# A change to a kernel

A Trainium2 kernel in raw Bass. Each change is traced through the code before it is run; then its result is given, and at the end why.

## The inputs

From the reference program:

~~~python
kernel_name = 'mk_decoder_preln_d1_seqx_r8_3a9c43'
~~~

The reference program's inputs, by name, type and shape:

~~~text
x: float32 [16, 128, 256]
ctx_2048: float32 [16, 128, 256]
L0_attn_Wq: float32 [256, 256]
L0_attn_Wk: float32 [256, 64]
L0_attn_Wv: float32 [256, 64]
L0_attn_Wo: float32 [256, 256]
L0_attn_head_scales: float32 [8]
L0_xattn_time_decay: float32 [256]
L0_xattn_time_first: float32 [256]
L0_ffn_w_gate: float32 [1024, 256]
L0_ffn_w_up: float32 [1024, 256]
L0_ffn_w_down: float32 [256, 1024]
~~~

## The kernel

This version passes the check below. Parts that the changes do not touch are left out, as marked.

~~~python
from contextlib import ExitStack
import numpy as np
import concourse.bass as bass
from concourse import mybir
F32 = mybir.dt.float32
F32R = mybir.dt.float32r
BF16 = mybir.dt.bfloat16
ALU = mybir.AluOpType
ACT = mybir.ActivationFunctionType
AX = mybir.AxisListType
P = 128
NB = 16
C = 256
KC = C // P
H, KVH, DH = 8, 2, 32
REP = H // KVH
NQK = H + KVH
QKW = NQK * DH
PW = QKW + KVH * DH
# ... lines 20 to 24 left out
SCALE = float(DH) ** -0.5
NEG = -1e9
ROUND = 1.5 * 2.0 ** 23
NP = NB // 2
TOK = 2 * P
T1 = P + 1
# ... lines 31 to 33 left out
def need(eng, sem, count):
    if count <= 0:
        return
    eng.wait_ge(sem, count)
def spread(ap, axis, n):
    ap = ap.unsqueeze(axis)
    shape = list(ap.shape)
    shape[axis] = n
    return ap.broadcast_to(shape)
# ... lines 43 to 60 left out
def decoder_layer(nc, t, out):
    with ExitStack() as ctx:
        def sb(name, shape, dt=F32):
            return ctx.enter_context(nc.sbuf_tensor(name, shape, dt))
        def two(name, shape, dt=F32):
            return [sb(f"{name}{p}", shape, dt) for p in range(2)]
        def sem(name):
            return ctx.enter_context(nc.semaphore(name))
        bank = [ctx.enter_context(nc.psum_tensor(f"bank{i}", [P, 512], F32)) for i in range(2)]
        wide = ctx.enter_context(nc.psum_tensor("wide", [P, 3, 1024], F32))
        x_res = sb("x_res", [P, NB, C])
# ... lines 72 to 76 left out
        ident = sb("ident", [P, P])
        ident_r = sb("ident_r", [P, P], F32R)
        ident_b = sb("ident_b", [P, P], BF16)
        mask_ts = sb("mask_ts", [P, 4 * P], BF16)
        mask_st = sb("mask_st", [P, 4 * P], BF16)
        diag_mask = sb("diag_mask", [104, H * P])
        pick_neg = sb("pick_neg", [40, H * P], F32R)
# ... lines 84 to 113 left out
        s_cst = sem("s_cst")
# ... lines 115 to 127 left out
        with ExitStack() as ph:
            def sa(name, shape, dt=F32):
                return [ph.enter_context(nc.sbuf_tensor(f"{name}{p}", shape, dt)) for p in range(2)]
# ... lines 131 to 136 left out
            xn = sa("a_xn", [P, C])
# ... lines 138 to 140 left out
            qk = sa("a_qk", [P, QKW])
            split_q = sa("a_split_q", [P, H * 2 * DH], F32R)
            split_k = sa("a_split_k", [P, 2 * KVH * 4 * DH], F32R)
            qkT = sa("a_qkT", [P, 1024], F32R)
            g_diag = sa("a_g_diag", [104, H * P], F32R)
            e_s = sa("a_e_s", [P, H * P])
            e_g = sa("a_e_g", [P, H * P])
# ... lines 148 to 152 left out
            rstd = ph.enter_context(nc.sbuf_tensor("a_rstd", [P, NB], F32))
            dq = sa("a_dq", [P, 4 * H * 3])
            proj_d = sa("a_proj_d", [P, 128])
            proj_v = [a[:, :].rearrange("t (a s y) -> t a s y", a=2, s=2)[:, :, :, 0:H] for a in proj_d]
            dir_hl = sa("a_dir_hl", [P, 192], F32R)
            mx = sa("a_mx", [P, H])
            m_row = sa("a_m_row", [40, P], F32R)
            row_sb = sa("a_row_sb", [40, 3 * P])
            g_row = [r[:, P:2 * P] for r in row_sb]
            k_row = [r[:, 2 * P:3 * P] for r in row_sb]
            stack = sa("a_stack", [104, 2, P], F32R)
            cmax = sa("a_cmax", [40, P])
            gm = sa("a_gm", [72, P])
# ... lines 166 to 172 left out
            bmv = sa("b_mv", [P, 2])
            bve = sa("b_ve", [P, 1])
            brstd = sa("b_rstd", [P, 1])
            bxn = sa("b_xn", [P, C])
            e_in = sa("b_e_in", [P, KC * T1])
            ev_in = sa("b_ev_in", [P, KC * T1])
            e_now = sa("b_e_now", [P, KC * P])
            ev_now = sa("b_ev_now", [P, KC * P])
            sum_e = sa("b_sum_e", [P, KC * T1])
            sum_ev = sa("b_sum_ev", [P, KC * T1])
            num = sa("b_num", [P, KC * P])
            dnm = sa("b_dnm", [P, KC * P])
            lnb = sa("b_ln", [P, KC * P])
            invb = sa("b_inv", [P, KC * P])
            y = sa("b_y", [P, KC * P])
            seg = lambda a, n: a[:, :].rearrange("c (s t) -> c s t", s=KC, t=n)
            lnd = sa("a_lnd", [P, REP * P])
            inv = sa("a_inv", [P, REP * P])
            att = sa("a_att", [P, REP * P])
            scores = wide[:, 0, :]
            scoresT = wide[:, 1, :]
            geo = wide[:, 2, :]
            rows = scores[:, 0:5 * P]
            turn, pj = bank[0], bank[1]
            pv_num, pv_den = bank[0], bank[1]
            wo_o = bank[1][:, 0:C]
# ... lines 199 to 205 stand in the diff
        c_xn = two("c_xn", [P, 2, C])
        x3T = two("c_x3T", [P, KC * TOK])
        qm = two("c_qm", [P, 2 * C])
        qb = two("c_qb", [P, 2 * C], BF16)
        dg = two("c_dg", [P, TOK])
# ... lines 211 to 234 left out
        h_both = [[sb(f"c_h_{n}{p}", [P, FB, TOK], F32R) for n in ("hi", "lo")] for p in range(2)]
# ... lines 236 to 249 left out
        with ExitStack() as ph:
# ... lines 251 to 253 left out
            def diagonal(p):
                cut = lambda a: a[:, :].rearrange("r (h t) -> r h t", h=H)
                return cut(g_diag[p]), spread(stack[p][:, 0, :].bitcast(F32), 1, H), cut(diag_mask)
# ... lines 257 to 310 left out
                    nc.gpsimd.tensor_tensor(c_rstd[p][:, :], c_ve[p][:, :], neg_half[:, 0:2], ALU.pow).then_inc(D["rstd"], 1)
# ... lines 312 to 325 left out
                        nc.gpsimd.tensor_tensor(qk[p][:, :], rot_c[p][:, :], rot_s[p][:, :], ALU.add).then_inc(A["qk"], 1)
# ... lines 327 to 340 left out
                        nc.gpsimd.tensor_tensor(seg(ev_now[p], P), seg(e_now[p], P), v, ALU.mult).then_inc(B["evn"], 1)
# ... lines 342 to 351 left out
                        nc.gpsimd.tensor_tensor(brstd[p][:, :], bve[p][:, :], neg_half[:, 0:1], ALU.pow).then_inc(B["rstd"], 1)
# ... lines 353 to 379 left out
            def _(act):
                nc.scalar.preload_act_table_set("natural_log_exp_and_others")
                act.wait_ge(s_init, 19)
                def ternary(n):
                    act.wait_ge(s_wq, 3)
                    raw = w_raw_all[:, bass.ts(n, PIECE)]
                    nc.scalar.activation(raw, raw, ACT.Identity, scale=w_inv[:, bass.ds(n, 1)],
                                         bias=round_c[:, :]).then_inc(s_rnd, 1)
                    act.wait_ge(s_rnd, n + 1)
                    nc.scalar.activation(w_tern_all[:, bass.ts(n, PIECE)], raw, ACT.Sign,
                                         bias=unround_c[:, :]).then_inc(s_tern, 1)
# ... lines 391 to 400 left out
                def scale2(u, p, i):
                    need(act, D["qs2"], 2 * u + i + 1)
                    need(act, D["t2"], 2 * (u - 1) + i + 1)
                    nc.scalar.activation(qm2[i][:, :], wide[:, 1 + i, :], ACT.Identity,
                                         scale=qs2[p][:, i:i + 1], bias=round_c[:, :]).then_inc(D["qm2"], 1)
# ... lines 406 to 409 left out
                def normed(u, p):
# ... lines 411 to 414 left out
                    for i in range(2):
                        nc.scalar.activation(c_xn[p][:, i, :], x_res[:, 2 * u + i, :], ACT.Identity,
                                             scale=c_rstd[p][:, i:i + 1], bias=shift[p][:, i:i + 1]).then_inc(D["xn"], 1)
# ... lines 418 to 421 left out
                def rounded(u, p):
                    need(act, D["qs"], u + 1)
                    need(act, D["qb"], u - 1)
                    for i in range(2):
                        nc.scalar.activation(qm[p][:, i * C:(i + 1) * C], hx[u][:, i * C:(i + 1) * C], ACT.Identity,
                                             scale=qs[p][:, i:i + 1], bias=round_c[:, :]).then_inc(D["qm"], 1)
# ... lines 428 to 430 left out
                def channels(u, p):
                    need(act, D["ts"], u + 1)
                    need(act, D["u"], 4 * (u - 1))
                    nc.scalar.copy(q_T[p][:, :], turn_q[u]).then_inc(D["qT"], 1)
                    need(act, D["z"], 4 * (u - 1))
                    nc.scalar.copy(s_row[p][:, :], turn_s[u]).then_inc(D["srow"], 1)
                def decays(u, p):
                    if u == 0:
                        act.wait_ge(s_grd, 4 + KC)
                    need(act, B["kt"], u + 1)
                    need(act, B["se"], u - 1)
                    need(act, B["ev"], u - 1)
                    need(act, B["dnm"], u - 1)
                    need(act, B["evn"], u - 1)
                    for k in range(KC):
                        nc.scalar.activation(seg(e_in[p], T1)[:, k, 1:T1], kt[:, k * P:k * P + P], ACT.Exp,
                                             bias=guard_n[:, k:k + 1]).then_inc(B["e"], 1)
# ... lines 448 to 459 stand in the diff
                        need(act, A["geo"], u - 1)
                        need(act, A["gd"], u - 1)
                        nc.scalar.copy(row_sb[p][:, :], rows[0:40, 0:3 * P]).then_inc(A["grow"], 1)
                        nc.scalar.copy(stack[p][0:64, :, :], rows[0:64, 3 * P:5 * P].rearrange("r (a t) -> r a t", a=2)).then_inc(A["stk"], 1)
                        need(act, A["grow"], u + 1)
                        need(act, A["nm"], u - 1)
                        nc.scalar.copy(m_row[p][0:8, :], row_sb[p][0:8, 0:P]).then_inc(A["mrow"], 1)
                        need(act, A["v"], u + 1)
                        need(act, A["pn"], u - 1)
                        nc.scalar.copy(v_now[p][:, :], v_in[p][:, :]).then_inc(A["vn"], 1)
                    if f is not None:
                        u, p = f
                        need(act, A["rot"], 3 * (u + 1))
                        if u == 4:
                            act.wait_ge(s_wq, 1)
                        need(act, A["vn"], u - 1)
# ... lines 476 to 494 stand in the diff
                        need(act, A["inv"], u - 1)
                        nc.scalar.activation(lnd[p][:, :], pv_den[:, :], ACT.Ln).then_inc(A["ln"], 1)
                        need(act, A["ln"], u + 1)
                        need(act, A["att"], u - 1)
# ... lines 499 to 521 stand in the diff
                            nc.scalar.copy(parts(dir_hl[p], c, step), proj_v[p][:, :, 0, :]).then_inc(A["hl"], 1)
                        if u == 2:
                            act.wait_ge(s_dld, 2 * 16)
                            nc.scalar.activation(decay_w[:, :], decay_in[:, :], ACT.Exp).then_inc(s_dcy, 1)
                            act.wait_ge(s_dcy, 1)
                            nc.scalar.activation(decay_e[:, :], decay_w[:, :], ACT.Exp, scale=-1.0).then_inc(s_dcy, 1)
                        if 1 <= u <= 3:
                            n = u - 1
                            act.wait_ge(s_ffld[n], 16)
                            if n:
# ... lines 532 to 539 stand in the diff
                    if f is not None:
                        normed(*f)
                    if m is not None:
                        silu(*m, 1)
                    if m is not None:
# ... lines 545 to 583 left out
            def _(pe):
                pe.wait_ge(s_init, 19)
                pe.wait_ge(s_idn, 16)
                def gate_up(u, p, j):
# ... lines 588 to 591 left out
                    for w, dst, s_free, s_done in ((w_tern[0], gate, "z", "g"), (w_tern[1], up, "h", "u")):
                        need(pe, D[s_free], 4 * u + j)
                        for m in range(2):
                            blk = j + FQ * m
                            for k in range(KC):
                                mm = nc.tensor.matmul(dst[:, m * TOK:(m + 1) * TOK],
# ... lines 598 to 600 left out
                def hadamard(u, p, i, half):
# ... lines 602 to 606 left out
                    for j in (2 * half, 2 * half + 1):
                        for m in range(2):
                            for part, a in enumerate((h_hi, h_lo)):
                                mm = nc.tensor.matmul(wide[:, 1 + i, m * 512:(m + 1) * 512],
# ... lines 611 to 614 left out
                def turn2(u, p, i):
                    need(pe, D["qm2"], 2 * u + i + 1)
                    for k in range(FB):
                        mm = nc.tensor.transpose(wide[:, 1 + i, k * P:k * P + P], qm2[i][:, k * P:k * P + P], ident[:, :])
                    mm.then_inc(D["t2"], 1)
                def project_down(u, p, i):
                    need(pe, D["q2T"], 2 * u + i + 1)
                    for k in range(FB):
                        mm = nc.tensor.matmul(down[i], q2T[i][:, k * P:k * P + P], w_tern[2][:, k * C:(k + 1) * C],
                                              start=(k == 0), stop=(k == FB - 1))
                    mm.then_inc(D["dn"], 1)
                def turn_x(u, p):
                    need(pe, D["xn"], 2 * (u + 1))
                    need(pe, D["srow"], u)
                    need(pe, A["att"], NB - 2 if u == 0 else NB)
                    for k in range(KC):
                        for i in range(2):
                            at = (2 * k + i) * P
                            mm = nc.tensor.transpose(c_turn[:, at:at + P], c_xn[p][:, i, k * P:k * P + P], ident[:, :])
                    mm.then_inc(D["t"], 1)
                def transformed(u, p):
# ... lines 636 to 644 left out
                    for i in range(2):
                        for k in range(KC):
                            mm = nc.tensor.matmul(hx[u][:, i * C:(i + 1) * C], x3T[p][:, (2 * k + i) * P:(2 * k + i + 1) * P],
# ... lines 648 to 658 left out
                def idle_work(dst, n):
                    for _ in range(n):
                        nc.tensor.matmul(dst[:, 0:P], ones[:, :], ones[:, :], start=True, stop=True)
                def context_out(u, p):
# ... lines 663 to 669 left out
                    for k in range(KC):
                        mm = nc.tensor.transpose(yt[:, k * P:k * P + P], y[p][:, k * P:k * P + P], ident[:, :])
                    mm.then_inc(B["yt"], 1)
                def keys(u, p):
                    need(pe, B["xn"], u + 1)
                    need(pe, A["eg"], upto(u + 2, NB))
                    need(pe, B["en"], KC * u)
# ... lines 677 to 683 stand in the diff
                        for half in range(2):
                            nc.tensor.matmul(scores[:, half * 512:half * 512 + 512], ident_b[:, :], mask_ts[:, :],
                                             start=True, stop=True)
                        for part in range(2):
                            for j in range(H // 2):
                                for half in range(2):
                                    r, g = slice(64 * half, 64 * half + 64), j // (REP // 2)
                                    col = half * 512 + j * P
                                    kc = 512 + (part * KVH + g) * P
                                    mm = nc.tensor.matmul(scores[:, col:col + P], qkT[p][r, j * P:j * P + P],
# ... lines 694 to 734 stand in the diff
                            pe.wait_ge(s_wld, 3 * 16)
                        need(pe, A["xT"], u + 1)
                        need(pe, A["x1"], u - 2)
                        need(pe, B["x2"], u - 4)
# ... lines 739 to 742 left out
                            nc.tensor.matmul(bank[1][:, PW:PW + 3], ones[:, :], w_abs[:, :], start=True, stop=True)
                        for k in range(KC):
                            mm = nc.tensor.matmul(pj[:, 0:PW], xT[p][:, k * P:k * P + P], w_qkv[:, k, :],
                                                  start=(k == 0), stop=(k == KC - 1))
# ... lines 747 to 762 stand in the diff
                        need(pe, A["eg"], u + 1)
                        need(pe, A["vn"], u + 1)
                        if f is not None:
                            need(pe, A["v"], f[0] + 1)
                            if u == 2:
                                pe.wait_ge(s_wq, 1)
                        need(pe, A["att"], u)
                        need(pe, A["x1"], u)
                        need(pe, B["x2"], u - 2)
                        for den in (True, False):
                            for q in range(2 * KVH):
                                g = q % KVH
                                e = (e_s, e_g)[q // KVH][p][:, :].rearrange("s (i n) -> s i n", i=2)
                                lhs = ones[:, 0:DH] if den else v_now[p][:, g * DH:g * DH + DH]
# ... lines 777 to 800 stand in the diff
                            pe.wait_ge(s_wox, REP)
                        need(pe, A["att"], u + 1)
                        need(pe, A["ln"], u + 1)
                        for i in range(REP):
# ... lines 805 to 822 stand in the diff
                        context_out(*d)
                def feed(f, m, h, b):
                    done = NP if f is None else f[0]
                    if m is not None:
# ... lines 827 to 868 left out
            def _(dve):
# ... lines 870 to 909 left out
                def hidden(u, p, j):
# ... lines 911 to 918 left out
                    lo, hi = hh[j % 2][:, 0:TOK], hh[j % 2][:, TOK:2 * TOK]
# ... lines 920 to 951 left out
                def pair_stats(u, p):
# ... lines 953 to 965 left out
                    nc.vector.tensor_tensor(c_ve[p][:, :], c_mv[p][:, :, 1], c_ve[p][:, :], ALU.add).then_inc(D["ve"], 1)
                def pair_scale(u, p):
# ... lines 968 to 978 left out
                    nc.vector.tensor_scalar(qs[p][:, :], rcp[p][:, :], 127.0, None, ALU.mult).then_inc(D["qs"], 1)
                    need(dve, D["dg"], u - 1)
                    need(dve, D["fac"], u - 1)
                    nc.vector.tensor_scalar(rs[p][:, :], amc[p][:, :], 1.0 / 127.0, None, ALU.mult).then_inc(D["rs"], 1)
                    need(dve, D["rs"], u + 1)
                    nc.vector.tensor_scalar(fac[:, bass.ts(u, 2)], rs[p][:, :], w_scale[:, 1:2], None, ALU.mult).then_inc(D["fac"], 1)
                def context_now(u, p):
                    need(dve, B["num"], u + 1)
                    need(dve, B["inv"], u + 1)
                    need(dve, B["yt"], u)
                    nc.vector.tensor_tensor(y[p][:, :], num[p][:, :], invb[p][:, :], ALU.mult).then_inc(B["y"], 1)
                def context_add(u, p):
                    need(dve, B["yt"], u + 1)
# ... lines 992 to 1009 stand in the diff
                        need(dve, B["dnm"], u)
                        nc.vector.tensor_tensor_scan(sum_e[p][:, :], decay[:, :], e_in[p][:, :], 0.0,
                                                     ALU.mult, ALU.add).then_inc(B["se"], 1)
                        need(dve, B["ev"], u + 1)
# ... lines 1014 to 1028 stand in the diff
                        need(dve, A["qk"], u - 1)
                        nc.vector.tensor_tensor(rot_c[p][:, :], pj[:, 0:QKW], cos_t[:, :], ALU.mult).then_inc(A["rot"], 1)
                        half = lambda a: a.rearrange("t (h s d) -> t h s d", h=NQK, s=2)
                        for s in range(2):
                            nc.vector.tensor_tensor(half(rot_s[p][:, :])[:, :, s, :], half(pj[:, 0:QKW])[:, :, 1 - s, :],
                                                    half(sin_t[:, :])[:, :, s, :], ALU.mult).then_inc(A["rot"], 1)
# ... lines 1035 to 1040 stand in the diff
                        nc.vector.tensor_tensor(ra[p][:, :], g_row[p][0:8, :], cmax[p][0:8, :], ALU.mult).then_inc(A["rab"], 1)
                        nc.vector.tensor_tensor(rb[p][:, :], g_row[p][32:40, :], cmax[p][32:40, :], ALU.mult).then_inc(A["rab"], 1)
                        need(dve, A["rab"], 2 * (u + 1))
                        need(dve, A["ghl"], 2 * (u - 1))
                        nc.vector.tensor_tensor(gm[p][64:72, :], ra[p][:, :], rb[p][:, :], ALU.max).then_inc(A["gm"], 1)
                        need(dve, A["gm"], u + 1)
                        need(dve, A["gd"], u - 1)
                        nc.vector.tensor_copy(stack[p][64:72, 0, :], gm[p][64:72, :]).then_inc(A["ghl"], 1)
# ... lines 1049 to 1064 stand in the diff
                        need(dve, A["tq"], u - 1)
                        qv = split_q[p][:, :].rearrange("t (h s d) -> t h s d", h=H, s=2)
                        nc.vector.tensor_tensor(
                            qv[:, :, 1, :], qk[p][:, 0:H * DH].rearrange("t (h d) -> t h d", h=H),
                            qv[:, :, 0, :].bitcast(F32), ALU.subtract).then_inc(A["lo"], 1)
                        kv = split_k[p][:, :].rearrange("t (s g r d) -> t s g r d", s=2, g=KVH, r=4)
# ... lines 1071 to 1088 stand in the diff
                        need(dve, A["dir"], u - 1)
                        qv = qk[p][:, :].rearrange("t (h d) -> t h d", h=NQK)
                        signed = dirs[:, :].rearrange("t (s h d) -> t s h d", s=2, h=H)
                        dv = dq[p][:, :].rearrange("t (a s h d) -> t a s h d", a=2, s=2, h=H)
                        nc.vector.tensor_tensor(dv[:, 0], spread(qv[:, 0:H, 0:3], 1, 2), signed, ALU.mult).then_inc(A["dq"], 1)
                        for g in range(KVH):
                            r = slice(g * REP, (g + 1) * REP)
                            nc.vector.tensor_tensor(dv[:, 1, :, r, :], spread(spread(qv[:, H + g, 0:3], 1, REP), 1, 2),
                                                    signed[:, :, r, :], ALU.mult).then_inc(A["dq"], 1)
# ... lines 1098 to 1100 left out
                        nc.vector.tensor_reduce(proj_v[p], dv, AX.X, ALU.add).then_inc(A["dir"], 1)
                    if e is not None and e[0] == 2:
                        dve.wait_ge(s_wold, 4 * KVH * 16)
                        nc.vector.tensor_scalar(head_mix[0:64, :], hs_in[0:64, :], -1.0, 1.0, ALU.mult, ALU.add).then_inc(s_mix, 1)
                        nc.vector.tensor_copy(head_mix[64:P, :], hs_in[64:P, :]).then_inc(s_mix, 1)
                        dve.wait_ge(s_mix, 2)
                        for i, h in enumerate((0, 2, 1, 3)):
                            nc.vector.tensor_scalar(w_o[:, i, :], w_o_raw[:, h, :], head_mix[:, h:h + 1], None,
                                                    ALU.mult).then_inc(s_wox, 1)
# ... lines 1110 to 1118 left out
                    if e is not None:
                        u, p = e
                        need(dve, A["t1"], u - 1)
                        if u % 4 == 0:
                            dve.wait_ge(A["rstd"], u // 4 + 1)
                        nc.vector.tensor_scalar(xn[p][:, :], x_res[:, u, :], mv[:, u, 0:1], rstd[:, bass.ds(u, 1)],
                                                ALU.subtract, ALU.mult).then_inc(A["xn"], 1)
                    if e is not None and e[0] == 0:
                        dve.wait_ge(s_idn, 16)
                        dve.wait_ge(s_cld, 7 * 16)
                        nc.vector.tensor_copy(ident_r[:, :], ident[:, :]).then_inc(s_cst, 1)
                        nc.vector.tensor_copy(ident_b[:, :], ident[:, :]).then_inc(s_cst, 1)
                        nc.vector.tensor_copy(pick_neg[:, :], pick_f[:, :]).then_inc(s_cst, 1)
                    if e is not None and e[0] == 9:
# ... lines 1133 to 1139 stand in the diff
                        need(dve, B["yt"], u - 1)
                        nc.vector.tensor_tensor(x_res[:, u, :], x_res[:, u, :], wo_o, ALU.add).then_inc(A["x1"], 1)
                    if e is not None and e[0] == 3:
                        dve.wait_ge(s_dld, 2 * 16)
# ... lines 1144 to 1146 left out
                        nc.vector.tensor_scalar(guard_n[:, :], guard[:, :], -1.0, None, ALU.mult).then_inc(s_grd, 1)
                        nc.vector.tensor_tensor(first_g[:, :], first_in[:, :], guard[:, :], ALU.subtract).then_inc(s_grd, 1)
                        dve.wait_ge(s_dcy, 2)
                        for k in range(KC):
# ... lines 1151 to 1158 stand in the diff
                        need(dve, B["mv"], u - 1)
                        need(dve, B["carry"], u - 1)
                        nc.vector.memset(carry[p][:, :], 0.0).then_inc(B["carry"], 1)
                        nc.vector.bn_stats(bst6[p][:, :], x_res[:, u, :]).then_inc(B["st6"], 1)
                        need(dve, B["rstd"], u - 1)
                        need(dve, B["xn"], u - 1)
                        need(dve, B["st6"], u + 1)
                        nc.vector.memset(bve[p][:, :], LN_EPS).then_inc(B["eps"], 1)
                        nc.vector.bn_aggr(bmv[p][:, :], bst6[p][:, :]).then_inc(B["mv"], 1)
                        need(dve, B["eps"], u + 1)
                        need(dve, B["mv"], u + 1)
                        nc.vector.tensor_tensor(bve[p][:, :], bmv[p][:, 1:2], bve[p][:, :], ALU.add).then_inc(B["ve"], 1)
# ... lines 1171 to 1212 left out
def constants():
    pos = np.arange(P, dtype=np.float32)[:, None]
    inv = (1.0 / np.float32(10000.0) ** (np.arange(0, DH, 2, dtype=np.float32) / np.float32(DH))).astype(np.float32)
# ... lines 1216 to 1239 left out
        "mask_st": np.tile(np.where(tri[:, None] > tri[None, :], NEG, 0.0), (1, REP)).astype(bf),
# ... lines 1241 to 1268 left out
~~~

## The check

Each version is built for the chip and then run in the instruction-level simulator with its race detector on. The run must end, and the outputs must be finite and agree with the reference within bounds. A version can fail by a data race, a semaphore race, a deadlock, NaN or inf, wrong values, a read of memory that it has not written, or a refusal by the build. The simulator fills memory that was never written with NaN and refuses most reads of bytes that still belong to an earlier tile.

## Change 1, to the kernel above

~~~diff
--- before.py
+++ after.py
@@ -199,7 +199,7 @@
             kt = wide[:, 2, 0:C]
             yt = bank[1][:, C:2 * C]
             names = ("st6 mv ve rstd xn t1 xT proj rot qk v hi lo dq dir tq qT s mx rows mrow grow stk hl cmx ghl "
-                     "rab gm gd nm es geo eg pd pn vn ln inv att wo x1").split()
+                     "rab gm gd sT nm es geo eg pd pn vn ln inv att wo x1").split()
             A = {n: sem(f"sa_{n}") for n in names}
             names = "carry st6 eps mv ve rstd xn kt e en ev evn se sev num dnm ln inv y yt x2".split()
             B = {n: sem(f"sb_{n}") for n in names}
@@ -448,12 +448,25 @@
                     for k in range(KC):
                         nc.scalar.activation(seg(e_now[p], P)[:, k, 1:P], kt[:, k * P + 1:k * P + P], ACT.Exp,
                                              bias=first_g[:, k:k + 1]).then_inc(B["en"], 1)
+                def geometric_weights(u, p):
+                    need(act, A["geo"], u + 1)
+                    need(act, A["pn"], u - 1)
+                    nc.scalar.activation(e_g[p][:, :], geo[:, :], ACT.Exp).then_inc(A["eg"], 1)
                 def body(f, m, b, c, d):
+                    if m is not None:
+                        u, p = m
+                        need(act, A["tq"], u + 1)
+                        need(act, A["nm"], u - 1)
+                        nc.scalar.copy(qkT[p][:, :], scores[:, :]).then_inc(A["qT"], 1)
                     if f is not None:
                         u, p = f
                         need(act, A["t1"], u + 1)
                         need(act, A["proj"], u - 1)
                         nc.scalar.copy(xT[p][:, :], turn[:, 0:C]).then_inc(A["xT"], 1)
+                    if b is not None and b[0] < NB - 1:
+                        geometric_weights(*b)
+                    if m is not None and m[0] >= 4:
+                        ternary(m[0] - 4)
                     if m is not None:
                         u, p = m
                         need(act, A["rows"], u + 1)
@@ -476,19 +489,14 @@
                         nc.scalar.copy(v_in[p][:, :], pj[:, QKW:PW]).then_inc(A["v"], 1)
                     if c is not None and m is not None:
                         decays(*c)
-                    if f is not None:
-                        u, p = f
-                        need(act, A["qk"], u + 1)
-                        need(act, A["tq"], u - 1)
-                        nc.scalar.copy(split_q[p][:, :].rearrange("t (h s d) -> t h s d", h=H, s=2)[:, :, 0, :],
-                                       qk[p][:, 0:H * DH].rearrange("t (h d) -> t h d", h=H)).then_inc(A["hi"], 1)
-                        nc.scalar.copy(split_k[p][:, 0:512 // 2].rearrange("t (g r d) -> t g r d", g=KVH, r=4),
-                                       spread(qk[p][:, H * DH:QKW].rearrange("t (g d) -> t g d", g=KVH), 2, 4)).then_inc(A["hi"], 1)
-                    if m is not None:
-                        u, p = m
-                        need(act, A["nm"], u + 1)
-                        need(act, A["pn"], u - 1)
-                        nc.scalar.activation(e_s[p][:, :], scoresT[:, :], ACT.Exp, scale=SCALE).then_inc(A["es"], 1)
+                    if d is not None:
+                        u, p = d
+                        need(act, B["dnm"], u + 1)
+                        need(act, B["inv"], u - 1)
+                        nc.scalar.activation(lnb[p][:, :], dnm[p][:, :], ACT.Ln).then_inc(B["ln"], 1)
+                        need(act, B["ln"], u + 1)
+                        need(act, B["y"], u - 1)
+                        nc.scalar.activation(invb[p][:, :], lnb[p][:, :], ACT.Exp, scale=-1.0).then_inc(B["inv"], 1)
                     if b is not None:
                         u, p = b
                         need(act, A["pd"], u + 1)
@@ -499,23 +507,23 @@
                         nc.scalar.activation(inv[p][:, :], lnd[p][:, :], ACT.Exp, scale=-1.0).then_inc(A["inv"], 1)
                     if c is not None and m is None:
                         decays(*c)
+                    if f is not None:
+                        u, p = f
+                        need(act, A["qk"], u + 1)
+                        need(act, A["tq"], u - 1)
+                        nc.scalar.copy(split_q[p][:, :].rearrange("t (h s d) -> t h s d", h=H, s=2)[:, :, 0, :],
+                                       qk[p][:, 0:H * DH].rearrange("t (h d) -> t h d", h=H)).then_inc(A["hi"], 1)
+                        nc.scalar.copy(split_k[p][:, 0:512 // 2].rearrange("t (g r d) -> t g r d", g=KVH, r=4),
+                                       spread(qk[p][:, H * DH:QKW].rearrange("t (g d) -> t g d", g=KVH), 2, 4)).then_inc(A["hi"], 1)
                     if m is not None:
                         u, p = m
-                        need(act, A["geo"], u + 1)
-                        nc.scalar.activation(e_g[p][:, :], geo[:, :], ACT.Exp).then_inc(A["eg"], 1)
-                    if d is not None:
-                        u, p = d
-                        need(act, B["dnm"], u + 1)
-                        need(act, B["inv"], u - 1)
-                        nc.scalar.activation(lnb[p][:, :], dnm[p][:, :], ACT.Ln).then_inc(B["ln"], 1)
-                        need(act, B["ln"], u + 1)
-                        need(act, B["y"], u - 1)
-                        nc.scalar.activation(invb[p][:, :], lnb[p][:, :], ACT.Exp, scale=-1.0).then_inc(B["inv"], 1)
+                        need(act, A["nm"], u + 1)
+                        need(act, A["pn"], u - 1)
+                        nc.scalar.activation(e_s[p][:, :], scoresT[:, :], ACT.Exp, scale=SCALE).then_inc(A["es"], 1)
+                    if m is not None and m[0] == NB - 1:
+                        geometric_weights(*m)
                     if f is not None:
                         u, p = f
-                        need(act, A["tq"], u + 1)
-                        need(act, A["nm"], u - 1)
-                        nc.scalar.copy(qkT[p][:, :], scores[:, :]).then_inc(A["qT"], 1)
                         need(act, A["dir"], u + 1)
                         need(act, A["rows"], u - 1)
                         for c, step in ((0, 64), (32, 72)):
@@ -532,8 +540,6 @@
                                 act.wait_ge(s_wabs, n)
                             nc.scalar.activation(w_junk, w_raw[n][:, :], ACT.Abs,
                                                  accum_out=w_abs[:, n:n + 1]).then_inc(s_wabs, 1)
-                    if m is not None and m[0] >= 4:
-                        ternary(m[0] - 4)
                 def feed(f, m, h, b):
                     if m is not None:
                         silu(*m, 0)
@@ -677,7 +683,43 @@
                     for k in range(KC):
                         mm = nc.tensor.transpose(kt[:, k * P:k * P + P], bxn[p][:, k * P:k * P + P], ident[:, :])
                     mm.then_inc(B["kt"], 1)
+                def geometric(u, p):
+                    need(pe, A["eg"], u)
+                    need(pe, B["en"], KC * (u - 1))
+                    for g in range(2):
+                        nc.tensor.matmul(geo[:, g * 512:g * 512 + 512], ident_b[:, :], mask_st[:, :],
+                                         start=True, stop=True)
+                    need(pe, A["stk"], u + 1)
+                    need(pe, A["gd"], u + 1)
+                    for g in range(2):
+                        mm = nc.tensor.matmul(geo[:, g * 512:g * 512 + 512], stack[p][:, 1, :],
+                                              g_diag[p][:, g * 512:g * 512 + 512], start=False, stop=True,
+                                              skip_group_check=True)
+                    mm.then_inc(A["geo"], 1)
                 def body(f, m, b, c, d):
+                    if m is not None and m[0] == NB - 1:
+                        turn_x(0, 0)
+                    if m is not None:
+                        u, p = m
+                        if u == 0:
+                            pe.wait_ge(s_cst, 3)
+                        need(pe, A["hi"], 2 * (u + 1))
+                        need(pe, A["lo"], 2 * (u + 1))
+                        need(pe, A["mx"], u)
+                        need(pe, A["stk"], u)
+                        for j, sp in enumerate([split_q[p]] * 4 + [split_k[p]] * 4):
+                            mm = nc.tensor.transpose(scores[:, j * P:j * P + P].bitcast(F32R),
+                                                     sp[:, (j % 4) * P:(j % 4) * P + P], ident_r[:, :])
+                        mm.then_inc(A["tq"], 1)
+                    if f is not None:
+                        u, p = f
+                        need(pe, A["xn"], u + 1)
+                        need(pe, A["att"], u - 2)
+                        for k in range(KC):
+                            mm = nc.tensor.transpose(turn[:, k * P:k * P + P], xn[p][:, k * P:k * P + P], ident[:, :])
+                        mm.then_inc(A["t1"], 1)
+                    if b is not None and b[0] < NB - 1:
+                        geometric(*b)
                     if m is not None:
                         u, p = m
                         need(pe, A["qT"], u + 1)
@@ -694,41 +736,6 @@
                                                           qkT[p][r, kc:kc + P], start=False,
                                                           stop=True, skip_group_check=True)
                         mm.then_inc(A["s"], 1)
-                    if f is not None:
-                        u, p = f
-                        need(pe, A["xn"], u + 1)
-                        need(pe, A["att"], u - 2)
-                        for k in range(KC):
-                            mm = nc.tensor.transpose(turn[:, k * P:k * P + P], xn[p][:, k * P:k * P + P], ident[:, :])
-                        mm.then_inc(A["t1"], 1)
-                    if m is not None and m[0] == NB - 1:
-                        turn_x(0, 0)
-                    if m is not None:
-                        u, p = m
-                        need(pe, A["es"], u)
-                        for half in range(2):
-                            nc.tensor.matmul(scoresT[:, half * 512:half * 512 + 512], ident_b[:, :], mask_st[:, :],
-                                             start=True, stop=True)
-                        for part in range(2):
-                            for g in range(KVH):
-                                for half in range(2):
-                                    r, w = slice(64 * half, 64 * half + 64), 512 // KVH
-                                    col, kc = half * 512 + g * w, 512 + (part * KVH + g) * P
-                                    nc.tensor.matmul(scoresT[:, col:col + w], qkT[p][r, kc:kc + P],
-                                                     qkT[p][r, g * w:g * w + w], start=False, stop=True,
-                                                     skip_group_check=True)
-                    if m is not None:
-                        u, p = m
-                        need(pe, A["mx"], u + 1)
-                        nc.tensor.transpose(rows[0:8, 0:P], mx[p][:, :], ident[:, :])
-                        need(pe, A["dir"], u + 1)
-                        for a in range(2):
-                            nc.tensor.transpose(rows[0:40, (1 + a) * P:(2 + a) * P], proj_d[p][:, 64 * a:64 * a + 40], ident[:, :])
-                        need(pe, A["hl"], 4 * (u + 1))
-                        for a in range(2):
-                            mm = nc.tensor.transpose(rows[0:64, (3 + a) * P:(4 + a) * P].bitcast(F32R),
-                                                     dir_hl[p][:, 64 * a:64 * a + 64], ident_r[:, :])
-                        mm.then_inc(A["rows"], 1)
                     if f is not None:
                         u, p = f
                         if u == 0:
@@ -747,16 +754,18 @@
                         mm.then_inc(A["proj"], 1)
                         if u == 0:
                             idle_work(scoresT, 16)
-                    if c is not None and m is not None:
-                        keys(*c)
                     if m is not None:
                         u, p = m
-                        need(pe, A["mrow"], 2 * (u + 1))
-                        for h in range(H):
-                            mm = nc.tensor.matmul(scoresT[:, h * P:h * P + P], pick_neg[:, h * P:h * P + P],
-                                                  m_row[p][:, :], start=False, stop=True,
-                                                  skip_group_check=True)
-                        mm.then_inc(A["nm"], 1)
+                        need(pe, A["mx"], u + 1)
+                        nc.tensor.transpose(rows[0:8, 0:P], mx[p][:, :], ident[:, :])
+                        need(pe, A["dir"], u + 1)
+                        for a in range(2):
+                            nc.tensor.transpose(rows[0:40, (1 + a) * P:(2 + a) * P], proj_d[p][:, 64 * a:64 * a + 40], ident[:, :])
+                        need(pe, A["hl"], 4 * (u + 1))
+                        for a in range(2):
+                            mm = nc.tensor.transpose(rows[0:64, (3 + a) * P:(4 + a) * P].bitcast(F32R),
+                                                     dir_hl[p][:, 64 * a:64 * a + 64], ident_r[:, :])
+                        mm.then_inc(A["rows"], 1)
                     if b is not None:
                         u, p = b
                         need(pe, A["es"], u + 1)
@@ -777,24 +786,36 @@
                                 o = (pv_den if den else pv_num)[q * DH:q * DH + DH, :].rearrange("d (i n) -> d i n", i=2)
                                 mm = nc.tensor.matmul(o, lhs, e[:, :, g * 2 * P:(g + 1) * 2 * P], start=True, stop=True)
                             mm.then_inc(A["pd" if den else "pn"], 1)
+                    if m is not None:
+                        u, p = m
+                        need(pe, A["es"], u)
+                        for half in range(2):
+                            nc.tensor.matmul(scoresT[:, half * 512:half * 512 + 512], ident_b[:, :], mask_st[:, :],
+                                             start=True, stop=True)
+                        for part in range(2):
+                            for g in range(KVH):
+                                for half in range(2):
+                                    r, w = slice(64 * half, 64 * half + 64), 512 // KVH
+                                    col, kc = half * 512 + g * w, 512 + (part * KVH + g) * P
+                                    mm = nc.tensor.matmul(scoresT[:, col:col + w], qkT[p][r, kc:kc + P],
+                                                     qkT[p][r, g * w:g * w + w], start=False, stop=True,
+                                                     skip_group_check=True)
+                        mm.then_inc(A["sT"], 1)
+                    if c is not None and m is not None:
+                        keys(*c)
                     if c is not None and m is None:
                         keys(*c)
                     if m is not None:
                         u, p = m
-                        need(pe, A["eg"], u)
-                        need(pe, B["en"], KC * (u - 1))
-                        for g in range(2):
-                            nc.tensor.matmul(geo[:, g * 512:g * 512 + 512], ident_b[:, :], mask_st[:, :],
-                                             start=True, stop=True)
-                        if u == 0:
-                            idle_work(turn, 8)
-                        need(pe, A["stk"], u + 1)
-                        need(pe, A["gd"], u + 1)
-                        for g in range(2):
-                            mm = nc.tensor.matmul(geo[:, g * 512:g * 512 + 512], stack[p][:, 1, :],
-                                                  g_diag[p][:, g * 512:g * 512 + 512], start=False, stop=True,
+                        need(pe, A["sT"], u + 1)
+                        need(pe, A["mrow"], 2 * (u + 1))
+                        for h in range(H):
+                            mm = nc.tensor.matmul(scoresT[:, h * P:h * P + P], pick_neg[:, h * P:h * P + P],
+                                                  m_row[p][:, :], start=False, stop=True,
                                                   skip_group_check=True)
-                        mm.then_inc(A["geo"], 1)
+                        mm.then_inc(A["nm"], 1)
+                    if m is not None and m[0] == NB - 1:
+                        geometric(*m)
                     if b is not None:
                         u, p = b
                         if u == 0:
@@ -805,18 +826,6 @@
                             mm = nc.tensor.matmul(wo_o, att[p][:, i * P:i * P + P], w_o[:, i, :],
                                                   start=(i == 0), stop=(i == REP - 1))
                         mm.then_inc(A["wo"], 1)
-                    if f is not None:
-                        u, p = f
-                        if u == 0:
-                            pe.wait_ge(s_cst, 3)
-                        need(pe, A["hi"], 2 * (u + 1))
-                        need(pe, A["lo"], 2 * (u + 1))
-                        need(pe, A["mx"], u)
-                        need(pe, A["stk"], u)
-                        for j, sp in enumerate([split_q[p]] * 4 + [split_k[p]] * 4):
-                            mm = nc.tensor.transpose(scores[:, j * P:j * P + P].bitcast(F32R),
-                                                     sp[:, (j % 4) * P:(j % 4) * P + P], ident_r[:, :])
-                        mm.then_inc(A["tq"], 1)
                     if b is not None and b[0] == NB - 1:
                         turned_back(0, 0)
                     if d is not None and d[0] < NB - 2:
@@ -992,18 +1001,6 @@
                     need(dve, A["wo"], upto(u + 3, NB))
                     nc.vector.tensor_tensor(x_res[:, u, :], x_res[:, u, :], yt, ALU.add).then_inc(B["x2"], 1)
                 def body(e, f, m, b, c, d):
-                    if m is not None:
-                        u, p = m
-                        need(dve, A["s"], u + 1)
-                        need(dve, A["rows"], u - 1)
-                        nc.vector.tensor_reduce(mx[p][:, :], scores[:, :].rearrange("t (h s) -> t h s", h=H),
-                                                AX.X, ALU.max).then_inc(A["mx"], 1)
-                    if c is not None:
-                        u, p = c
-                        need(dve, B["rstd"], u + 1)
-                        need(dve, B["kt"], u - 1)
-                        nc.vector.tensor_scalar(bxn[p][:, :], x_res[:, u, :], bmv[p][:, 0:1], brstd[p][:, :],
-                                                ALU.subtract, ALU.mult).then_inc(B["xn"], 1)
                     if d is not None:
                         u, p = d
                         need(dve, B["e"], KC * (u + 1))
@@ -1014,15 +1011,30 @@
                         need(dve, B["num"], u)
                         nc.vector.tensor_tensor_scan(sum_ev[p][:, :], decay[:, :], ev_in[p][:, :], 0.0,
                                                      ALU.mult, ALU.add).then_inc(B["sev"], 1)
+                    if c is not None:
+                        u, p = c
+                        need(dve, B["rstd"], u + 1)
+                        need(dve, B["kt"], u - 1)
+                        nc.vector.tensor_scalar(bxn[p][:, :], x_res[:, u, :], bmv[p][:, 0:1], brstd[p][:, :],
+                                                ALU.subtract, ALU.mult).then_inc(B["xn"], 1)
                     if m is not None:
                         u, p = m
-                        need(dve, A["grow"], u + 1)
-                        need(dve, A["gm"], u - 1)
-                        nc.vector.tensor_tensor_scan(cmax[p][:, :], k_row[p][:, :], k_row[p][:, :],
-                                                     k_row[p][:, 0:1], ALU.max, ALU.max).then_inc(A["cmx"], 1)
-                        need(dve, A["mrow"], 2 * u + 1)
-                        nc.vector.tensor_tensor(m_row[p][32:40, :], row_sb[p][0:8, 0:P], m_row[p][0:8, :].bitcast(F32),
-                                                ALU.subtract).then_inc(A["mrow"], 1)
+                        need(dve, A["s"], u + 1)
+                        need(dve, A["rows"], u - 1)
+                        nc.vector.tensor_reduce(mx[p][:, :], scores[:, :].rearrange("t (h s) -> t h s", h=H),
+                                                AX.X, ALU.max).then_inc(A["mx"], 1)
+                    if d is not None:
+                        u, p = d
+                        need(dve, B["se"], u + 1)
+                        need(dve, B["en"], KC * (u + 1))
+                        need(dve, B["ln"], u)
+                        nc.vector.tensor_tensor(seg(dnm[p], P), seg(sum_e[p], T1)[:, :, 0:P], seg(e_now[p], P),
+                                                ALU.add).then_inc(B["dnm"], 1)
+                        need(dve, B["sev"], u + 1)
+                        need(dve, B["evn"], u + 1)
+                        need(dve, B["y"], u)
+                        nc.vector.tensor_tensor(seg(num[p], P), seg(sum_ev[p], T1)[:, :, 0:P], seg(ev_now[p], P),
+                                                ALU.add).then_inc(B["num"], 1)
                     if f is not None:
                         u, p = f
                         need(dve, A["proj"], u + 1)
@@ -1035,6 +1047,15 @@
                         if u == 4:
                             nc.vector.tensor_scalar(w_scale[:, :], bank[1][:, PW:PW + 3], 1.0 / (P * NW), Q_EPS,
                                                     ALU.mult, ALU.max).then_inc(s_wq, 1)
+                    if m is not None:
+                        u, p = m
+                        need(dve, A["grow"], u + 1)
+                        need(dve, A["gm"], u - 1)
+                        nc.vector.tensor_tensor_scan(cmax[p][:, :], k_row[p][:, :], k_row[p][:, :],
+                                                     k_row[p][:, 0:1], ALU.max, ALU.max).then_inc(A["cmx"], 1)
+                        need(dve, A["mrow"], 2 * u + 1)
+                        nc.vector.tensor_tensor(m_row[p][32:40, :], row_sb[p][0:8, 0:P], m_row[p][0:8, :].bitcast(F32),
+                                                ALU.subtract).then_inc(A["mrow"], 1)
                     if m is not None:
                         u, p = m
                         need(dve, A["cmx"], u + 1)
@@ -1049,16 +1070,6 @@
                         need(dve, A["ghl"], 2 * u + 1)
                         nc.vector.tensor_tensor(stack[p][96:104, 0, :], gm[p][64:72, :], stack[p][64:72, 0, :].bitcast(F32),
                                                 ALU.subtract).then_inc(A["ghl"], 1)
-                        need(dve, A["ghl"], 2 * (u + 1))
-                        need(dve, A["stk"], u + 1)
-                        need(dve, A["geo"], u - 1)
-                        nc.vector.tensor_tensor(*diagonal(p), ALU.mult).then_inc(A["gd"], 1)
-                    if b is not None:
-                        u, p = b
-                        need(dve, A["pn"], u + 1)
-                        need(dve, A["inv"], u + 1)
-                        need(dve, A["wo"], u)
-                        nc.vector.tensor_tensor(att[p][:, :], pv_num[:, :], inv[p][:, :], ALU.mult).then_inc(A["att"], 1)
                     if f is not None:
                         u, p = f
                         need(dve, A["hi"], 2 * (u + 1))
@@ -1071,18 +1082,20 @@
                         nc.vector.tensor_tensor(
                             kv[:, 1], spread(qk[p][:, H * DH:QKW].rearrange("t (g d) -> t g d", g=KVH), 2, 4),
                             kv[:, 0].bitcast(F32), ALU.subtract).then_inc(A["lo"], 1)
-                    if d is not None:
-                        u, p = d
-                        need(dve, B["se"], u + 1)
-                        need(dve, B["en"], KC * (u + 1))
-                        need(dve, B["ln"], u)
-                        nc.vector.tensor_tensor(seg(dnm[p], P), seg(sum_e[p], T1)[:, :, 0:P], seg(e_now[p], P),
-                                                ALU.add).then_inc(B["dnm"], 1)
-                        need(dve, B["sev"], u + 1)
-                        need(dve, B["evn"], u + 1)
-                        need(dve, B["y"], u)
-                        nc.vector.tensor_tensor(seg(num[p], P), seg(sum_ev[p], T1)[:, :, 0:P], seg(ev_now[p], P),
-                                                ALU.add).then_inc(B["num"], 1)
+                    if b is not None:
+                        u, p = b
+                        need(dve, A["pn"], u + 1)
+                        need(dve, A["inv"], u + 1)
+                        need(dve, A["wo"], u)
+                        nc.vector.tensor_tensor(att[p][:, :], pv_num[:, :], inv[p][:, :], ALU.mult).then_inc(A["att"], 1)
+                    if d is not None and d[0] < NB - 2:
+                        context_now(*d)
+                    if m is not None:
+                        u, p = m
+                        need(dve, A["ghl"], 2 * (u + 1))
+                        need(dve, A["stk"], u + 1)
+                        need(dve, A["geo"], u - 1)
+                        nc.vector.tensor_tensor(*diagonal(p), ALU.mult).then_inc(A["gd"], 1)
                     if f is not None:
                         u, p = f
                         need(dve, A["qk"], u + 1)
@@ -1133,7 +1146,7 @@
                         dve.wait_ge(s_ffc, 2 * 16)
                         nc.vector.tensor_copy(had512[:, :, :].rearrange("p a b -> p (a b)"), had_f[:, :]).then_inc(s_cst, 1)
                     if d is not None and d[0] < NB - 2:
-                        context_now(*d)
+                        context_add(*d)
                     if b is not None:
                         u, p = b
                         need(dve, A["wo"], u + 1)
@@ -1151,8 +1164,6 @@
                             nc.vector.tensor_scalar(decay[:, k * T1 + 1:(k + 1) * T1],
                                                     ones[:, :],
                                                     decay_e[:, k:k + 1], None, ALU.mult).then_inc(s_grd, 1)
-                    if d is not None and d[0] < NB - 2:
-                        context_add(*d)
                     if b is not None:
                         u, p = b
                         need(dve, A["x1"], u + 1)
~~~

### Trace

1. Hunks in order.
- Semaphore list: adds `A["sT"]`.
- ACT head: helper `geometric_weights` (`geo` to `e_g`). The `qkT` copy moves from stage f to m. `eg` runs for b<15. `ternary` moves early.
- ACT middle: `hi` copies and `es` move later, B `ln`/`inv` earlier, `eg(15)` follows `es(15)`.
- PE head: helper `geometric`. `turn_x(0,0)` comes first, `tq` moves from f to m, then `t1`, `geo(b)`.
- PE middle: `rows` after `proj`; `scoresT` products after `pd`/`pn` with an `sT` increment; `keys`, `nm`, `geo(15)`. `idle_work(turn, 8)` is dropped.
- DVE: reordered; `gd` later, `context_now` and `context_add` earlier.
No shape, operand or buffer is new.

2. Stage offsets. The drivers are left out, so the offsets come from the passing waits. `t1(u)` needs `att` u-2, `keys(u)` needs `eg` u+2, `proj(u)` needs `x2` u-4. These fit trip t with f=t, m=t-1, b=t-2, c=t-3, d=t-4.
New PE order: tq(m), t1(f), geo(b), s(m), proj(f), rows(m), pd/pn(b), sT(m), keys(c), nm(m), wo(b), yt(d).
New ACT order: qT(m), xT(f), eg(b), ternary, grow/stk/mrow/vn(m), v(f), decays(c), B ln/inv(d), A ln/inv(b), hi(f), es(m), hl(f).
New DVE order: scans(d), bxn(c), mx(m), dnm/num(d), rot(f), cmx/mrow/gm/ghl(m), lo(f), att(b), y(d), gd(m), dir(f), xn(e), x2(d), x1(b), stats(b).

3. Is there a cycle in a middle trip? t=8: f=8, m=7, b=6, c=5, d=4.
- tq(7) needs hi 16, lo 16, mx 7, stk 7: all from trip 7.
- geo(6) needs eg 6, en 10 (block 4), stk 7, gd 7: trip 7.
- eg(6) needs geo 7 and pn 5. s(7) needs qT 8, ACT's first instruction.
- mx(7) follows scans(4) and bxn(5), whose inputs come from trip 7.
- rows(7) needs mx 8, dir 8, hl 32. grow(7) follows. v(8) needs rot 27, and rot(8) needs proj 9, issued before rows.
- pd/pn(6) needs es 7, eg 7, vn 7, v 9, att 6, x1 6, x2 4. v(8) stands ahead of decays(5) on ACT.
- keys(5) needs B xn 6, eg 7, en 10; decays(5) needs kt 6.
- lo(8) needs hi 18. Ahead of hi(8) on ACT are decays(5), ln(4) needing dnm 5, and ln(6) needing pd 7. None depends on DVE work after lo(8).
- nm(7) needs sT 8 and mrow 16; DVE's mrow precedes lo(8).
- att(6) needs inv 7, y(4) needs B inv 5, wo(6) needs att 7.
Every wait points to earlier work.

4. Can `context_add(d)` ahead of `x1(b)` block? It needs yt 5 and wo 7, both at the end of PE's trip. The waits of `context_out` are left out. The printed `need(dve, B["yt"], u - 1)` makes x1(6) itself wait for yt(4), so yt(4) cannot be waiting for x1(6). The two adds write `x_res[:, 4]` and `x_res[:, 6]`, which are disjoint.

5. Does `num(d)`, now ahead of `rot(f)`, stall on GpSimd? It needs `B["evn"]` u+1, and the `evn` line is printed after the `qk` line, which consumes rot. If `evn` ran for d in the same trip, num(d), rot(f), qk(f), evn(d) would form a cycle; for c it is a trip old. The stage is left out.

6. `ternary(0)` now runs early in t=5 and waits `s_wq` 3. The first increment is `w_scale` at f=4, trip 4. The other two are left out. The in-place write of `raw` stays behind that same wait.

7. The `geo`/`kt` bank (`wide[:, 2]`). Could `geo(u)` overwrite `kt` unread? The last `kt` written before geo(6) is keys(4) in trip 7, and `need(pe, B["en"], KC * (u - 1))` = 10 covers block 4. Could keys(5) overwrite geo(6) unread? `need(pe, A["eg"], upto(u + 2, NB))` = 7 is eg(6).
Last trips: t=16 runs geo(14), keys(13), geo(15). geo(15) needs eg 15, en 28 from decays(13), and gd 16. gd(15) sits after att(14) and y(12), ahead of context_add(12), which needs wo(14), so no cycle. eg reaches 16 once, since `b[0] < NB - 1` skips block 15 at t=17. keys(14) needs eg 16, which is met.

8. `scores`. tq(u) waits for mx u and stk u, the readers of block u-1. s(u) waits for qT u+1, and rows(u) for mx u+1. The chain tq, qT, s, mx, rows, stk is unbroken. At t=1, `pe.wait_ge(s_cst, 3)` travelled with tq(0) and precedes the first printed use of `ident_r`, `ident_b` and `pick_neg`.

9. `scoresT`. sT(u) waits `A["es"]` u before its `start=True` mask matmuls. `keys` in between writes `wide[:, 2]`, other banks, so the accumulation bits that `nm` needs stay set. `sT` gains 1 per block on the last matmul, is incremented only by PE, and nm(u) waits for u+1. The Trainium skill, "PSUM — Partial Sum Buffer", states that matmuls complete in program order, so that increment covers the group.

10. bank0 and bank1. pn(6) overwrites `turn`: `need(pe, A["v"], f[0] + 1)` runs through rot(8), proj(8) and xT(8). t1(9) waits att 7. proj(9) waits x1 7 and x2 5; ln(6) is covered because wo(6) waited `A["ln"]` 7. The dropped `idle_work(turn, 8)` carried no wait or increment.

11. `turn_x(0,0)` at the top of t=16 needs att 14, from trip 15, and `D["xn"]` 2. The bank of `c_turn`, its reader and the place of `normed(0)` are left out. pn(14) now precedes nm(15), but it still follows waits on eg 15 and mx 16, which are ACT and DVE work of trip 16.

12. Double buffers, reuse at distance two.
- `qkT`: qT(u) needs nm u-1; nm(u-2) follows s and sT of that block.
- `split_q`/`split_k`: hi(u) and lo(u) need tq u-1, issued a trip earlier.
- `e_g`, `e_s`, `v_now`: pn u-1.
- `stack`, `g_diag`: stk(u) and gd(u) need geo u-1; geo(u-2) runs in trip u, these in trip u+1.
- `row_sb`: grow(u) needs gd u-1 and geo u-1. PE waited mrow 2(u-1) at nm(u-2), before geo(u-2).
- `dir_hl`: the `hl` block lost the `tq` and `nm` waits with the moved copy, and keeps `dir` u+1 and `rows` u-1, its producer and its reader.
- `dnm`, `num`, `lnb`, `invb`, `y`: each wait moved with its instruction.

13. Weighing. The printed lines show no cycle, no unordered access and no count that disagrees; the arithmetic is unchanged. Three places rest on unprinted lines, each of which would be a deadlock or a race if unfavourable: the stage of `evn`, the later `s_wq` increments, and `c_turn`. The riskiest new printed access is geo(b) writing over `kt` a trip later than before, closed by `need(pe, B["en"], KC * (u - 1))`, with the `eg` wait in `keys` closing the reverse direction. The version is expected to pass.

Verdict before the run: it passes the check (chance of passing: 69 in 100).

### Result

The version passed the check. It also gave the right result on a Trainium2 chip.

## Why change 1 passed

A near version failed with a data race:

~~~text
PsumBankConflict: PSUM bank conflict (core 0): PE WRITE(wide) and the earlier PE WRITE(wide) both use PSUM bank 5, partitions 0-31, and nothing orders them: the earlier instruction is PE instruction #65 and engine PE is only synchronized with PE instructions through #55. PSUM collision: two Tensor Engine matmuls from different row tiles (stationary operands at SBUF partitions 64 and 0, tiling mode 64x128) write the same PSUM bank quadrant (partitions 0-127 and 0-127) without ordering. The PE array runs different row tiles of one tiling mode concurrently; on trn2 this is NRT error 1004 (PSUM_COLLISION) at 4 or more fp32 columns per matmul and silently wrong sums at 1-2 columns.
[cut]
~~~

From that version to this one:

~~~diff
--- before.py
+++ after.py
@@ -200,5 +200,5 @@
             yt = bank[1][:, C:2 * C]
             names = ("st6 mv ve rstd xn t1 xT proj rot qk v hi lo dq dir tq qT s mx rows mrow grow stk hl cmx ghl "
-                     "rab gm gd nm es geo eg pd pn vn ln inv att wo x1").split()
+                     "rab gm gd sT nm es geo eg pd pn vn ln inv att wo x1").split()
             A = {n: sem(f"sa_{n}") for n in names}
             names = "carry st6 eps mv ve rstd xn kt e en ev evn se sev num dnm ln inv y yt x2".split()
@@ -798,7 +798,8 @@
                                     r, w = slice(64 * half, 64 * half + 64), 512 // KVH
                                     col, kc = half * 512 + g * w, 512 + (part * KVH + g) * P
-                                    nc.tensor.matmul(scoresT[:, col:col + w], qkT[p][r, kc:kc + P],
+                                    mm = nc.tensor.matmul(scoresT[:, col:col + w], qkT[p][r, kc:kc + P],
                                                      qkT[p][r, g * w:g * w + w], start=False, stop=True,
                                                      skip_group_check=True)
+                        mm.then_inc(A["sT"], 1)
                     if c is not None and m is not None:
                         keys(*c)
@@ -807,4 +808,5 @@
                     if m is not None:
                         u, p = m
+                        need(pe, A["sT"], u + 1)
                         need(pe, A["mrow"], 2 * (u + 1))
                         for h in range(H):
~~~

The tightest place is `scoresT`, written by the mask matmuls, then by the score products and then by the `nm` matmuls.

With `wide` after the two single banks, `scoresT = wide[:, 1, :]` covers banks 4 and 5, and its columns 512 to 1023 are bank 5, the bank in the message. The products with `half` = 1 take `qkT[p][r, ...]` at partitions 64 to 127 and write `col = half * 512 + g * w`. The `nm` matmuls for h = 4 to 7 write the same columns with `pick_neg`, a 40-row operand at partition 0. These two groups are the pair in the message, which gives bank 5, partitions 64 and 0 and tiling mode 64x128: the repair below adds an order between them, and the fault is gone.

The rule comes from the message and from the Trainium skill, "PSUM — Partial Sum Buffer", which agree: different row tiles of one tiling mode may not write one bank and quadrant together, and software must order them.

`need(pe, A["sT"], u + 1)`, fed by `mm.then_inc(A["sT"], 1)`, gives that order. The near version lacks both lines.

In the original kernel the same matmuls were separated by the `rows` transposes. `nm` waited `A["mrow"]`, which follows `grow`, which follows `rows`. After the move, `rows(u)` precedes the products, so that wait no longer covers them.

The trace in hindsight. Step 9 holds the deciding line: it counts `sT` and ties nm(u) to u+1. It never asks what the wait prevents, the row-tile collision in bank 5, and step 13 ranks `geo` over `kt` as the riskiest access instead.

Steps 2, 4, 5, 6 and 11 rested on left-out lines: the drivers, the waits of `context_out`, the stage of `evn`, the later `s_wq` increments and the bank of `c_turn`. The pass settles that none of them deadlocks or races in the simulator.

To carry over. When matmul groups on PE are reordered in raw Bass, check each pair that writes one PSUM bank from stationary operands at different start partitions. An indirect wait chain through another engine may have been the only order between them, and the move can remove it.
